# A change to a kernel

A Trainium2 kernel in raw Bass. Each change is traced through the code before it is run; then its result is given, and at the end why.

## The inputs

From the reference program:

~~~python
kernel_name = 'mk_xattn_ffn_d1_seqx_r2_817f7c'
~~~

The reference program's inputs, by name, type and shape:

~~~text
x: float32 [4, 1024, 512]
ctx_1024: float32 [4, 1024, 512]
L0_ffn_W_r: float32 [512, 512]
L0_ffn_W_k: float32 [512, 512]
L0_ffn_W_v: float32 [512, 512]
L0_ffn_mu_r: float32 [512]
L0_ffn_mu_k: float32 [512]
~~~

## The kernel

This version passes the check below. Parts that the changes do not touch are left out, as marked.

~~~python
import concourse.bass as bass
from concourse import mybir
from contextlib import ExitStack
FP32 = mybir.dt.float32
BF16 = mybir.dt.bfloat16
FP16 = mybir.dt.float16
FP8 = mybir.dt.float8e5
FP8E4 = mybir.dt.float8e4
U8 = mybir.dt.uint8
FP32R = mybir.dt.float32r
ALU = mybir.AluOpType
ACT = mybir.ActivationFunctionType
B, N, C = 4, 1024, 512
P = 128
KC = C // P
JT = N // P
SEG, W = P // B, N * B // P
SKEW = 3
LV = SEG // JT
PADR = SKEW * (LV - 1)
ROWS = N + PADR
TB = 64
NT = 1120
NBLK = -(-NT // TB)
LEN = [min(TB, NT - TB * k) for k in range(NBLK)]
RING = 2 * TB
HALF = TB // 2
RAW = 4
RR = 8
BIG = 1e30
GAIN = 2.0**113
INSIDE, BESIDE = 120, 36
SPREAD, DIAG, UP = 2.0**-96, 2.0**-116, 2.0**-100
MAGIC = 12582912.0
NTILE = B * N // P
NIB = N // P
GT = 4
NG = NTILE // GT
FT = 2
FW = FT * P
FG = NTILE // FT
GB = JT // FT
assert NT % 2 == 0 and NT - 3 >= N - 1 + SKEW * (SEG - 1) and NBLK % 2 == 0 and N % TB == 0
MAP_AFTER = {(1, 3): (0, 1), (2, 3): (2,), (3, 3): (3,), (4, 2): (4,), (5, 1): (5,), (5, 3): (6,), (6, 2): (7,),
             (7, 0): (8,), (7, 3): (9,)}
PREP = {10: (7, 6), 11: (5, 4), 12: (3, 2), 13: (1, 0)}
WPREP = {14: range(0, 4), 15: range(4, 8), 16: range(8, 12)}
UC = 2
STAGES = tuple(range(N // P - UC, -1, -UC))
UNITS = [(c, b) for c in STAGES for b in range(B)]
EARLY = len(UNITS) - B
STAGE_BLOCK = [P * c // TB for c in STAGES]
LATER = EARLY - B
UNIT_AT = {STAGE_BLOCK[u // B] - 1 - u % B: u for u in range(LATER)}
UNIT_AT.update({STAGE_BLOCK[u // B] - u % B: u for u in range(LATER + 1, EARLY)})
ENDING = 9
BUILD_AFTER = {0: 1, 2: 2, 6: 3}
EBANK = (2, 3, 6, 7)
def pair(buf, r, lo, hi):
    ring = buf.shape[1]
    r %= ring
    if r == ring - 1:
        return buf[:, ring - 1::-(ring - 1), lo:hi]
    return buf[:, r:r + 2, lo:hi]
def pair_down(buf, r):
    r %= buf.shape[1]
    return buf[:, r:r + 2, W - 1::-1]
def dtw_ffn_kernel(nc, x, ctx_in, w_r, w_k, w_v, mu_r, mu_k, out):
    with ExitStack() as es:
        def sb(name, shape, dt=FP32):
            return es.enter_context(nc.sbuf_tensor(name, shape, dt))
        def sem(name):
            return es.enter_context(nc.semaphore(name))
        d_scr = nc.dram_tensor("d_scratch", (B * ROWS + NT - N, N), FP32, kind="Internal").ap()
        ch_scr = nc.dram_tensor("choice_scratch", (NBLK - 2, P, TB * (W + 1)), BF16, kind="Internal").ap()
        cnt_scr = nc.dram_tensor("count_scratch", (2 * P, NT), FP32, kind="Internal").ap()
        part_scr = nc.dram_tensor("part_scratch", (NIB, P, B, 2, C), FP32R, kind="Internal").ap()
        reg_a = sb("reg_a", [P, KC * B * N])
        with nc.sbuf_tensor("reg_b", [P, 30176], FP32) as reg_b:
            pass
        def operand(name, words):
            return sb(name, [P, words], FP32R)
        with nc.sbuf_tensor("before_halves", [P, 4096], FP32), nc.sbuf_tensor("halves", [P, 8 * C], FP32R) as halves:
            halves = halves.rearrange("p (a q c) -> p a q c", a=4, q=2)
        wT = [operand("w_high_part", 3 * KC * C), operand("w_low_part", 3 * KC * C)]
        slot = [operand("slot0", 4 * UC * C), operand("slot1", 4 * UC * C)]
        xk = [operand("xk_high", KC * FW), operand("xk_low", KC * FW)]
        kact = [operand("kact_high", KC * FW), operand("kact_low", KC * FW)]
        xr = [operand("xr_high", KC * FW), operand("xr_low", KC * FW)]
        sb("above", [P, 30176 - 6 * KC * C - 8 * UC * C - 6 * KC * FW])
        xk, kact, xr = ([t.rearrange("p (k t) -> p k t", k=KC) for t in x] for x in (xk, kact, xr))
        wT = [t.rearrange("p (m k c) -> p m k c", m=3, k=KC) for t in wT]
# ... lines 93 to 101 left out
        magic = sb("magic", [P, 3])
# ... lines 103 to 121 left out
        padm = sb("padm", [P, NT - N], BF16)
# ... lines 123 to 125 left out
        etmp = sb("etmp", [P, 4, C])
        def part(region, at, size, pattern=None, dt=FP32, **dims):
            a = region[:, at:at + size]
            if dt != FP32:
                a = a.bitcast(dt)
            return a.rearrange(pattern, **dims) if pattern else a
        filler = iota1[:, 0:C // 2].bitcast(BF16)
        xnT = part(reg_a, 0, KC * B * N, "p (k t) -> p k t", k=KC)
        acc = part(reg_a, 0, NTILE * C, "p (n c) -> p n c", n=NTILE)
# ... lines 135 to 140 left out
        raw = part(reg_b, 16512, RAW * TB * W // 2, "p (t w) -> p t w", FP16, t=RAW * TB)
        raw_bytes = part(reg_b, 16512, RAW * TB * W // 2, "p (t w z) -> p t w z", FP8, t=RAW * TB, w=W)
        raw_up, raw_leaves = raw_bytes[:, :, :, 0], raw_bytes[:, :, :, 1]
        choice = part(reg_b, 20608, RING * (W + 1) // 2, "p (t w) -> p t w", BF16, t=RING)
# ... lines 145 to 153 left out
        at = 6 * KC * C + 8 * UC * C + 6 * KC * FW
# ... lines 155 to 159 left out
        sig = [etmp[:, 2], etmp[:, 3]]
        sqj = work[:, 0:C]
        dist = work[:, :]
        mix = etmp[:, 0:2, :].rearrange("p a (k t) -> p (a k) t", t=FW)
        ps = [es.enter_context(nc.psum_tensor(f"ps{n}", [P, 512], FP32)) for n in range(8)]
# ... lines 165 to 183 left out
        aa_ready = sem("aa_ready")
        dve_step = sem("dve_step")
        d_in_psum = sem("d_in_psum")
        d_taken = sem("d_taken")
        d_staged = sem("d_staged")
        level_written = [sem(f"level_written{g}") for g in range(JT)]
        level_loaded = [sem(f"level_loaded{g}") for g in range(JT)]
        d_written = [sem(f"d_written{a}") for a in range(4)]
        d_loaded = [sem("d_loaded0"), sem("d_loaded1")]
        late_loaded = sem("late_loaded")
        fwd_block = sem("fwd_block")
        choice_mapped = sem("choice_mapped")
        choice_written = [sem("choice_written0"), sem("choice_written1")]
        choice_loaded = [sem("choice_loaded0"), sem("choice_loaded1")]
        halves_high = sem("halves_high")
        halves_in_psum = sem("halves_in_psum")
        halves_low = sem("halves_low")
        halves_written = [sem(f"halves_written{a}") for a in range(4)]
        w_in_psum = sem("w_in_psum")
        w_high = sem("w_high")
        w_rest = sem("w_rest")
        w_split = sem("w_split")
        bwd_block = sem("bwd_block")
        bwd_half = sem("bwd_half")
        bwd_ending = sem("bwd_ending")
# ... lines 209 to 223 left out
        late_pm_ready = sem("late_pm_ready")
# ... lines 225 to 234 left out
        mix_high = sem("mix_high")
        mix_split = sem("mix_split")
# ... lines 237 to 243 left out
        v_in_psum = sem("v_in_psum")
        rv_ready = sem("rv_ready")
        y_ready = sem("y_ready")
        y_written = sem("y_written")
        x_level = x.rearrange("b (g p) c -> g p b c", p=P)
        x_h = x.rearrange("b (g q p) c -> (b g) p q c", q=GT, p=P)
        out_h = out.rearrange("b (g q p) c -> (b g) p q c", q=FT, p=P)
# ... lines 251 to 253 left out
        TURN_BANK = (4, 5, 7)
        TURN_X = {g: GT * (g + (g > 0)) for g in range(JT)}
        TURN_CTX = {n: GT if n == 0 else GT * (JT + n) for n in range(NIB)}
        JOBS = JT + 2 * B * (NIB - 1)
        def written(n, h, b):
            o = 2 * B * (n - 1) + B * h + b
            return d_written[o % 4], 16 * (o // 4 + 1)
        def skewed(stage, b):
            return bass.AP(cnt_scr.tensor, SEG * b * NT + SKEW * (SEG - 1) + P * STAGES[stage] + 1,
                           [[NT - SKEW, SEG], [P * NT - 1, 2], [1, P * UC]])
        LATE = P + SKEW * SEG // 2
        def rows_needed(k):
            return min((TB * k + LEN[k] - 1) // P, NIB - 1)
        def lanes_from(b, lane, t, lanes, steps):
            q = SEG - 1 - lane
            return bass.AP(d_scr.tensor, (PADR + ROWS * b + t - SKEW * q) * N + W * q,
                           [[SKEW * N - W, lanes], [N, steps], [1, W]])
        block = es.enter_context(nc.Block())
        @block.sync
        def _(sp):
            def load_x(g):
                sp.dma_start(xs[g], x_level[g]).then_inc(x_loaded[g], 16)
            def load_ctx(n):
                if n >= 2:
                    sp.wait_ge(turned_in_psum, TURN_CTX[n - 2] + B)
                    sp.wait_ge(aa_ready, B * (n - 1))
                sp.dma_start(ctxn[n % 2], ctx_h[n]).then_inc(ctx_loaded[n % 2], 16)
            def load_level(g):
                sp.wait_ge(level_written[g], 16)
                for k in range(2):
                    t = max(TB * k, SKEW * LV * g)
                    if t >= TB * (k + 1):
                        continue
                    first = k == 0 or t > TB
                    for b in range(B):
                        lane = SEG - LV * (g + 1)
                        sp.dma_start(dring[SEG * b + lane:SEG * b + lane + LV, k, t - TB * k:TB, 0:W],
                                     lanes_from(b, lane, t, LV, TB * (k + 1) - t))\
                          .then_inc(level_loaded[g] if first else d_loaded[1], 16)
            load_x(0)
            load_ctx(0)
# ... lines 295 to 309 left out
            for k in range(2, NBLK):
# ... lines 311 to 323 left out
                else:
                    for b in range(B):
                        sp.wait_ge(*written(n, 0, b))
                        sp.wait_ge(*written(n, 1, b))
                        sp.dma_start(dring[SEG * b:SEG * b + SEG, k % 2, 0:LEN[k], 0:W],
                                     lanes_from(b, 0, TB * k, SEG, LEN[k])).then_inc(d_loaded[k % 2], 16)
                while at < min(NIB - 1, n + 3):
                    at += 1
# ... lines 332 to 345 left out
            for g in range(NG):
                sp.dma_start(acc[:, GT * g:GT * g + GT], x_h[g]).then_inc(x_again[g], 16)
            def load_choice(k):
                sp.dma_start(choice[:, TB * (k % 2):TB * (k % 2) + TB, :].rearrange("p t w -> p (t w)"), ch_scr[k])\
                  .then_inc(choice_loaded[k % 2], 16)
            sp.wait_ge(choice_written[0], 16 * (NBLK // 2 - 1))
            sp.wait_ge(choice_written[1], 16 * (NBLK // 2 - 1))
            sp.wait_ge(fwd_block, NBLK + 1)
            for k in reversed(range(NBLK)):
                i = NBLK - 1 - k
                sp.wait_ge(bwd_block, i + 1)
                if k >= 2:
                    load_choice(k - 2)
                sp.wait_ge(cnt_rounded, i + 1)
                sp.dma_start(cnt_h[:, :, TB * k:TB * k + LEN[k]], cnt[:, k % 2, :, 0:LEN[k]])\
                  .then_inc(cnt_written[k % 2], 16)
                if k in STAGE_BLOCK:
                    stage = STAGE_BLOCK.index(k)
                    sp.wait_ge(cnt_written[1], 16 * (i // 2 + 1))
                    sp.wait_ge(cnt_written[0], 16 * ((i + 1) // 2))
                    if stage:
                        sp.wait_ge(path_in_psum, stage)
                    for b in range(B if stage < len(STAGES) - 1 else B // 2):
                        sp.dma_start(cun[SEG * b:SEG * b + SEG], skewed(stage, b)).then_inc(cun_loaded, 16)
            for g in range(FG):
                sp.wait_ge(y_ready, FT * (g + 1))
                sp.dma_start(out_h[g], acc[:, FT * g:FT * g + FT]).then_inc(y_written, 16)
            sp.wait_ge(y_written, 16 * FG)
        @block.gpsimd
        def _(pool):
            steps = [0]
            def after(ins):
                steps[0] += 1
                ins.then_inc(pool_chain, 1)
                pool.wait_ge(pool_chain, steps[0])
            after(pool.memset(ident[:, :], 0.0))
            after(pool.affine_select(out=ident[:, :], in_=ident[:, :], compare_op=ALU.not_equal, fill=1.0,
                                     base=0, pattern=[[-1, P]], channel_multiplier=1))
            after(pool.iota(iota1[:, :], pattern=[[1, N]], base=1, channel_multiplier=0,
                            allow_small_or_imprecise_dtypes=True))
            after(pool.memset(tiny[:, :], 1e-34))
            after(pool.memset(one[:, :], 1.0))
            after(pool.tensor_copy(identw[:, :], ident[:, :]))
            after(pool.memset(sel[:, :, :], 1.0))
            after(pool.affine_select(out=sel[:, :, :], in_=sel[:, :, :], compare_op=ALU.is_ge, fill=0.0,
                                     base=0, pattern=[[-3, B], [0, P]], channel_multiplier=1))
            after(pool.affine_select(out=sel[:, :, :], in_=sel[:, :, :], compare_op=ALU.is_ge, fill=0.0,
                                     base=2, pattern=[[3, B], [0, P]], channel_multiplier=-1))
            pool.memset(eps[:, :], 1e-5).then_inc(const_ready, 1)
            after(pool.memset(dring[:, :, :, :], 0.0))
# ... lines 396 to 398 left out
            pool.dma_start(d_scr[B * ROWS:B * ROWS + NT - N].rearrange("i c -> (i c)").rearrange("(p c) -> p c", p=P),
                           dring[:, 0, 0:(NT - N) * N // P // W, 0:W]).then_inc(pad_written, 16)
            after(pool.memset(rrow[:, :, :], BIG))
            for b in range(B):
# ... lines 403 to 421 left out
            for g in range(JT):
# ... lines 423 to 429 left out
                after(pool.tensor_copy(bs[:, a, :, 1], bbr[:, a]))
                after(pool.tensor_tensor(bs[:, a, :, 2], bbr[:, a], bs[:, a, :, 1], ALU.subtract))
                pool.sem_inc(bs_ready, 1)
            pool.wait_ge(turned_in_psum, TURN_X[5] + GT)
            after(pool.memset(part(reg_b, 22720, 2 * pitch), 0.0))
            after(pool.memset(beside[:, :, 1], BESIDE))
            r = NT % RING
            after(pool.memset(ring[:, r, 1:W + 2], GAIN))
            for b in range(B):
                q = ring[SEG * b:SEG * b + SEG, r, W + 1:W + 2]
                after(pool.affine_select(out=q, in_=q, compare_op=ALU.not_equal, fill=-GAIN, base=1 - SEG,
                                         pattern=[[0, 1]], channel_multiplier=1))
            after(pool.memset(choice[:, :, W:W + 1], 0.0))
            pool.sem_inc(zero_ready, 1)
            def load_parts(u):
                c, b = UNITS[u]
                if u >= EARLY + 2:
                    pool.wait_ge(exp_in_psum, JT * (u - EARLY - 1))
                elif u >= 2:
                    pool.wait_ge(early_in_psum, JT * (u - 1))
                pool.dma_start(parts[u % 2], part_scr[c:c + UC, :, b].rearrange("i p q c -> p i q c"))\
                  .then_inc(parts_loaded[u % 2], 16)
            for a in range(4):
                pool.wait_ge(halves_written[a], 16 * NIB)
            pool.wait_ge(fwd_block, NBLK + 1)
            pool.wait_ge(choice_mapped, NBLK - 2)
            load_parts(0)
            load_parts(1)
            for u in range(EARLY):
                if u >= 1:
                    load_parts(u + 1)
                if u % B == B - 1 and u < LATER:
                    pool.wait_ge(cun_loaded, 16 * B * (u // B + 2))
                tile = JT * UNITS[u][1]
                for h in range(2):
                    if u < B:
                        pool.wait_ge(x_again[tile // GT + h], 16)
                    pool.wait_ge(early_taken, JT * u + 4 * h + 4)
                    if u:
                        pool.wait_ge(early_added[h], 16 * u)
                    pool.dma_start(acc[:, tile + 4 * h:tile + 4 * h + 4], estage[h],
                                   accum_op=ALU.add).then_inc(early_added[h], 16)
            load_parts(EARLY + 1)
            def low_mix(g, m, dst):
                for h in range(2):
                    n = 4 * g + 2 * m + h
                    pool.wait_ge(mix_high, n + 1)
                    pool.tensor_tensor(dst[1][:, 2 * h:2 * h + 2], mix[:, 2 * h:2 * h + 2],
                                       dst[0][:, 2 * h:2 * h + 2].bitcast(FP32), ALU.subtract).then_inc(mix_split, 1)
            low_mix(0, 0, xk)
            low_mix(0, 1, xr)
            for g in range(FG):
                for h in range(2):
                    n = 2 * g + h
                    pool.wait_ge(k_high, n + 1)
                    pool.tensor_tensor(kact[1][:, 2 * h:2 * h + 2], krelu[h].rearrange("p (k t) -> p k t", t=FW),
                                       kact[0][:, 2 * h:2 * h + 2].bitcast(FP32), ALU.subtract).then_inc(k_ready, 1)
                if g + 1 < FG:
                    low_mix(g + 1, 0, xk)
                    low_mix(g + 1, 1, xr)
                if g in (2, 6):
                    load_parts(EARLY + 2 + g // 4)
        @block.scalar
        def _(act):
            def first_deviation(g):
                act.wait_ge(stats_ready, g + 1)
                if g >= 4:
                    act.wait_ge(xn_ready, GT * (g - 3))
                act.activation(sd[:, g % 4], mv[:, g % 4, :, 1], ACT.Sqrt, bias=eps[:, 0:1]).then_inc(sd_ready, 1)
            def take_turned(q, dst):
                act.wait_ge(turned_in_psum, q + 1)
                act.activation(dst, ps[TURN_BANK[q % 3]][:, :].rearrange("p (k t) -> p k t", k=KC), ACT.Copy)\
                   .then_inc(turned, 1)
            def row_squares(n):
                act.wait_ge(ctx_loaded[n % 2], 16 * (n // 2 + 1))
                if n >= 2:
                    act.wait_ge(d_taken, JT + 2 * B * (n - 2))
                for b in range(B):
                    if B * n + b:
                        act.wait_ge(aa_ready, B * n + b)
                    act.activation(sqj, ctxn[n % 2][:, b], ACT.Square, accum_out=aa[:, n % 2, b:b + 1])\
                        .then_inc(aa_ready, 1)
            def take_level(g):
                for b in range(B):
                    take_turned(TURN_X[g] + b, xnT[:, :, N * b + P * g:N * b + P * g + P])
            def take_rows(n):
                if n >= 2:
                    act.wait_ge(d_in_psum, JT + 2 * B * (n - 2))
                for b in range(B):
                    take_turned(TURN_CTX[n] + b, ctxT[n % 2][:, :, P * b:P * b + P])
            def column_terms(g):
                act.wait_ge(bbt_in_psum, g + 1)
                act.activation(bbT[:, P * g:P * g + P], ps[6][0:3 * B, 0:P], ACT.Copy, scale=-0.5).then_inc(bbt_ready, 1)
            def level_out(g):
                if g >= 2:
# ... lines 525 to 532 left out
                act.wait_ge(d_taken, g + 1)
                act.activation(dst, dst, ACT.Sqrt, bias=tiny[:, 0:1]).then_inc(d_staged, 1)
                act.wait_ge(d_staged, g + 1)
                act.dma_start(d_h[PADR:PADR + P, :, P * g:P * g + P], dst.rearrange("p (b c) -> p b c", b=B))\
                   .then_inc(level_written[g], 16)
            def distances_out(n, h, b):
                o = 2 * B * (n - 1) + B * h + b
                if o < 4:
                    act.wait_ge(level_written[JT - 2 + o // 2], 16)
                else:
                    act.wait_ge(d_written[o % 4], 16 * (o // 4))
                act.wait_ge(aa_ready, B * (n + 1))
                dst = dstage[:, o % 4]
                act.wait_ge(d_in_psum, JT + o + 1)
                act.activation(dst, ps[(JT + o) % 4][:, :], ACT.Relu, bias=aa[:, n % 2, b:b + 1], scale=-2.0)\
                   .then_inc(d_taken, 1)
                act.wait_ge(d_taken, JT + o + 1)
                act.activation(dst, dst, ACT.Sqrt, bias=tiny[:, 0:1]).then_inc(d_staged, 1)
                act.wait_ge(d_staged, JT + o + 1)
                act.dma_start(d_h[PADR + P * n:PADR + P * n + P, b, C * h:C * h + C], dst)\
                   .then_inc(d_written[o % 4], 16)
            def map_choices(k):
                act.wait_ge(fwd_block, k + 2)
                if k >= 2:
                    act.wait_ge(choice_written[k % 2], 16 * (k // 2))
                act.activation(choice[:, TB * (k % 2):TB * (k % 2) + LEN[k], 0:W],
                               raw[:, TB * (k % RAW):TB * (k % RAW) + LEN[k], :], ACT.Relu, bias=magic[:, 2:3],
                               scale=SPREAD).then_inc(choice_mapped, 1)
                if k < NBLK - 2:
                    act.wait_ge(choice_mapped, k + 1)
                    act.dma_start(ch_scr[k], choice[:, TB * (k % 2):TB * (k % 2) + TB, :]
                                  .rearrange("p t w -> p (t w)")).then_inc(choice_written[k % 2], 16)
            act.wait_ge(const_ready, 1)
            act.activation(minus[:, :], ident[:, :], ACT.Copy, scale=-1.0).then_inc(minus_ready, 1)
            first_deviation(0)
            first_deviation(1)
            take_level(0)
            first_deviation(2)
            take_rows(0)
# ... lines 572 to 595 left out
            def split_rows(c):
# ... lines 597 to 599 left out
                for b in range(B):
                    if q >= B:
                        act.wait_ge(halves_written[b], 16 * (q // B))
                    act.activation(halves[:, b, 0], ctxn[c % 2][:, b], ACT.Copy).then_inc(halves_high, 1)
                for b in range(B):
                    act.wait_ge(halves_in_psum, q + b + 1)
                    act.activation(halves[:, b, 1], ps[6 + b % 2][:, :], ACT.Copy).then_inc(halves_low, 1)
                    act.wait_ge(halves_low, q + b + 1)
                    act.dma_start(part_scr[c, :, b].bitcast(FP32), halves[:, b].bitcast(FP32)).then_inc(halves_written[b], 16)
            def split_weights(n):
                at = (slice(None), n // KC, slice(None), slice(P * (n % KC), P * (n % KC) + P))
                bank = ps[6 + n % 2][:, :].rearrange("p (k t) -> p k t", k=KC)
                act.wait_ge(w_in_psum, n + 1)
                act.activation(wT[0][at], bank, ACT.Copy).then_inc(w_high, 1)
                act.wait_ge(w_rest, n + 1)
                act.activation(wT[1][at], bank, ACT.Copy).then_inc(w_split, 1)
            for k in range(10, NBLK):
                for c in PREP.get(k, ()):
# ... lines 618 to 625 left out
            def after(ins):
                steps[0] += 1
                ins.then_inc(dist_step, 1)
                act.wait_ge(dist_step, steps[0])
            def path_part(u, i, step):
                b = u % B
                if step == 0:
                    after(act.activation(dist, iota1[:, :], ACT.Abs, bias=path[:, 0, i, b:b + 1], scale=2.0))
                elif step == 1:
                    after(act.activation(dist, dist, ACT.Relu, bias=path[:, 1, i, b:b + 1]))
                else:
                    act.activation(pm[u % 2][:, i], dist, ACT.Relu, bias=one[:, 0:1], scale=-1.0).then_inc(pm_ready, 1)
                    act.wait_ge(pm_ready, UC * u + i + 1)
            def take_early(u, m):
                q = JT * u + m
                if u and m % 4 == 0:
                    act.wait_ge(early_added[m // 4], 16 * u)
                act.wait_ge(early_in_psum, q + 1)
                act.activation(estage[m // 4][:, m % 4], ps[EBANK[m % 4]][:, :], ACT.Copy).then_inc(early_taken, 1)
            for k in reversed(range(NBLK)):
# ... lines 646 to 652 left out
                m = n if k else HALF
                act.activation(hist[:, k % 2, 0:m], ring_bytes[:, at:at + m, 1:W + 1], ACT.Copy).then_inc(hist_ready, 1)
                u = UNIT_AT.get(k)
                more = u is not None and u % B < B - 1
# ... lines 657 to 664 left out
                act.activation(cmid[:, :, 0:n], ps[k % 2][:, 0:2 * n].rearrange("p (t q) -> p q t", q=2), ACT.Identity,
                               bias=magic[:, 0:1], scale=1.0 / INSIDE).then_inc(cnt_taken, 1)
                if i >= 2:
                    act.wait_ge(cnt_written[k % 2], 16 * (i // 2))
# ... lines 669 to 691 left out
            for a in range(2):
                act.wait_ge(cnt_written[a], 16 * (NBLK // 2))
            act.wait_ge(path_in_psum, len(STAGES) - 1)
            for b in range(B // 2, B):
                act.dma_start(cun[SEG * b:SEG * b + SEG], skewed(len(STAGES) - 1, b)).then_inc(cun_loaded, 16)
            def deviation(g):
                act.wait_ge(stats2_ready, g + 1)
                if g >= 2:
                    act.wait_ge(xn2_ready, FT * (g - 1))
                act.activation(sd[:, g % 4, 0:FT], mv[:, g % 4, 0:FT, 1], ACT.Sqrt, bias=eps[:, 0:1])\
                    .then_inc(sd2_ready, 1)
            def take_transposes(g):
                act.wait_ge(border_ready, g + 1)
                for n in range(FT * g, FT * g + FT):
                    act.wait_ge(t2_in_psum, n + 1)
                    act.activation(xT[:, :, 1 + P * (n % FT):1 + P * (n % FT) + P],
                                   ps[2 + n % 2][:, :].rearrange("p (k t) -> p k t", k=KC), ACT.Copy)\
                       .then_inc(t2_ready, 1)
            def high_mix(g, m, dst):
                if g:
                    act.wait_ge(r_in_psum if m else k_in_psum, FT * g)
                for h in range(2):
                    n = 4 * g + 2 * m + h
                    act.wait_ge(mix_ready, 2 * (n + 1))
                    act.activation(dst[0][:, 2 * h:2 * h + 2], mix[:, 2 * h:2 * h + 2], ACT.Copy).then_inc(mix_high, 1)
            def sigmoid(n):
                act.wait_ge(r_in_psum, n + 1)
                if n >= 2:
                    act.wait_ge(y_ready, n - 1)
                act.activation(sig[n % 2], ps[6][:, :], ACT.Sigmoid).then_inc(sig_ready, 1)
            deviation(0)
            take_transposes(0)
# ... lines 724 to 726 left out
            for g in range(FG):
                for h in range(2):
                    n = 2 * g + h
                    act.wait_ge(k_in_psum, n + 1)
                    if g:
                        act.wait_ge(k_ready, n - 1)
                    act.activation(krelu[h], ps[4 + h][:, :], ACT.Relu).then_inc(k_relu_done, 1)
                    act.wait_ge(k_relu_done, n + 1)
                    act.activation(krelu[h], krelu[h], ACT.Square).then_inc(k_squared, 1)
                    act.wait_ge(k_squared, n + 1)
                    if g:
                        act.wait_ge(v_in_psum, FT * g)
                    act.activation(kact[0][:, 2 * h:2 * h + 2], krelu[h].rearrange("p (k t) -> p k t", t=FW), ACT.Copy)\
                       .then_inc(k_high, 1)
# ... lines 741 to 750 left out
        def _(pe):
            def busy(n, bank):
                for _ in range(n):
                    pe.matmul(ps[bank][:, :], identw[:, :], filler, start=True, stop=True)
            def turn(q, src):
                if q >= 3:
                    pe.wait_ge(turned, q - 2)
                for k in range(KC):
                    last = pe.transpose(ps[TURN_BANK[q % 3]][:, P * k:P * k + P], src[:, P * k:P * k + P], ident[:, :])
                last.then_inc(turned_in_psum, 1)
            def turn_level(g, tiles):
                for b in tiles:
                    pe.wait_ge(xn_ready, GT * g + b + 1)
                    turn(TURN_X[g] + b, xs[g][:, b])
            def turn_rows(n):
                pe.wait_ge(ctx_loaded[n % 2], 16 * (n // 2 + 1))
                for b in range(B):
                    turn(TURN_CTX[n] + b, ctxn[n % 2][:, b])
            def level_terms(g):
                pe.wait_ge(bs_ready, g + 1)
                if g:
                    pe.wait_ge(bbt_ready, g)
                pe.matmul(ps[6][0:3 * B, 0:P], bs[:, g % 2].rearrange("p b j -> p (b j)"), identw[:, :], start=True, stop=True)\
                  .then_inc(bbt_in_psum, 1)
# ... lines 775 to 788 left out
            def distances(n, h, b):
                q = JT + 2 * B * (n - 1) + B * h + b
                pe.wait_ge(d_taken, q - 3)
                for k in range(KC):
                    pe.matmul(ps[q % 4][:, :], ctxT[n % 2][:, k, P * b:P * b + P],
                              xnT[:, k, N * b + C * h:N * b + C * h + C], start=(k == 0), stop=False)
                pe.matmul(ps[q % 4][:, :], sel[:, b, :], bbT[:, C * h:C * h + C], start=False, stop=True)\
                  .then_inc(d_in_psum, 1)
# ... lines 797 to 843 left out
            def row_counts(stage):
                pe.wait_ge(cun_loaded, 16 * B * (stage + 1))
                if stage:
                    pe.wait_ge(dist_step, 4 * B * (stage - 1) * UC // 2 + stage)
                for q in range(2):
                    for i in range(UC):
# ... lines 850 to 857 left out
            def early_expand(u):
                c, b = UNITS[u]
                pe.wait_ge(pm_ready, UC * (u + 1))
                pe.wait_ge(parts_loaded[u % 2], 16 * (u // 2 + 1))
                for m in range(JT):
# ... lines 863 to 873 left out
            for k in reversed(range(NBLK)):
# ... lines 875 to 877 left out
                for lo, hi in ((0, n),) if k else ((HALF, TB), (0, HALF)):
# ... lines 879 to 887 left out
                    for j in range(W):
                        cells = hist[:, k % 2, lo:hi, j].unsqueeze(2).broadcast_to([P, hi - lo, 2])
                        last = pe.matmul(sums, identb[:, :], cells, start=False, stop=(j == W - 1))
                last.then_inc(cnt_in_psum, 1)
# ... lines 892 to 897 left out
            busy(16, 5)
            row_counts(len(STAGES) - 1)
            busy(8, 5)
            def expand(g):
                b = g // GB
                u = EARLY + b
                pe.wait_ge(parts_loaded[u % 2], 16 * (u // 2 + 1))
                for n in range(FT * g, FT * g + FT):
                    if n >= 2:
                        pe.wait_ge(xmid_ready, n - 1)
                    j = P * (n % JT)
                    for i in range(UC):
                        pe.wait_ge(late_pm_ready, UC * (b + (n >= 2 * FT)) + i + 1)
                        for h in range(2):
                            last = pe.matmul(ps[n % 2][:, :], pm[u % 2][:, i, j:j + P], parts[u % 2][:, i, h],
                                             start=(i == 0 and h == 0), stop=(i == UC - 1 and h == 1))
                    last.then_inc(exp_in_psum, 1)
            def transposes(g):
                for n in range(FT * g, FT * g + FT):
                    pe.wait_ge(xn2_ready, n + 1)
                    if n >= 2:
                        pe.wait_ge(t2_ready, n - 1)
                    for k in range(KC):
                        last = pe.transpose(ps[2 + n % 2][:, P * k:P * k + P], xn2[:, n % FT, P * k:P * k + P],
                                            ident[:, :])
                    last.then_inc(t2_in_psum, 1)
            def product(dst, a, at_a, b, at_b):
                terms = [(i, j, c) for c in range(KC) for i, j in ((0, 0), (0, 1), (1, 0))]
                for i, j, c in terms:
                    last = pe.matmul(dst, a[i][at_a(c)], b[j][at_b(c)], start=((i, j, c) == terms[0]),
                                     stop=((i, j, c) == terms[-1]))
                return last
            every = slice(None)
            pe.wait_ge(cnt_rounded, NBLK)
            pe.wait_ge(early_taken, JT * EARLY)
            pe.wait_ge(path_ready, 1)
# ... lines 934 to 939 left out
            for g in range(FG):
                pe.wait_ge(mix_split, 4 * g + 2)
                for h in range(2):
                    if g:
                        pe.wait_ge(k_relu_done, 2 * (g - 1) + h + 1)
                    for q in range(2):
                        m = P * (2 * h + q)
                        last = product(ps[4 + h][:, FW * q:FW * q + FW], wT, lambda c: (every, 1, c, slice(m, m + P)),
                                       xk, lambda c: (every, c))
                    last.then_inc(k_in_psum, 1)
                if g + 1 < FG:
                    transposes(g + 1)
                if g + 2 < FG:
                    expand(g + 2)
                pe.wait_ge(mix_split, 4 * g + 4)
                for n in range(FT * g, FT * g + FT):
                    t = P * (n % FT)
                    if n:
                        pe.wait_ge(sig_ready, n)
                    product(ps[6][:, :], xr, lambda c: (every, c, slice(t, t + P)),
                            wT, lambda c: (every, 0, c)).then_inc(r_in_psum, 1)
                    pe.wait_ge(k_ready, 2 * (g + 1))
                    if n:
                        pe.wait_ge(rv_ready, n)
                    product(ps[7][:, :], kact, lambda c: (every, c, slice(t, t + P)),
                            wT, lambda c: (every, 2, c)).then_inc(v_in_psum, 1)
        @block.vector
        def _(dve):
            steps = [0]
            def after(ins):
                steps[0] += 1
                ins.then_inc(dve_step, 1)
                dve.wait_ge(dve_step, steps[0])
            def stats(src, g, tiles, ready):
                for q in range(tiles):
                    last = dve.bn_stats(stat[:, q], src[:, q])
                after(last)
                for q in range(tiles):
                    last = dve.bn_aggr(mv[:, g % 4, q], stat[:, q])
                after(last)
                dve.sem_inc(ready, 1)
            def normalise(dst, src, g, tiles, sd_sem, ready):
                dve.wait_ge(sd_sem, g + 1)
                after(dve.reciprocal(rstd[:, g % 4, 0:tiles], sd[:, g % 4, 0:tiles]))
                for q in range(tiles):
                    dve.tensor_scalar(dst[:, q], src[:, q], mv[:, g % 4, q, 0:1], rstd[:, g % 4, q:q + 1],
                                      ALU.subtract, ALU.mult).then_inc(ready, 1)
            def split_squares(g):
                a = g % 2
                col = bb[:, GT * g:GT * g + GT]
                after(dve.tensor_tensor(bbq[:, a], rstd[:, g % 4], rstd[:, g % 4], ALU.mult))
                dve.scalar_tensor_tensor(col, mv[:, g % 4, :, 1], float(C), bbq[:, a], ALU.mult, ALU.mult)\
                   .then_inc(bb_ready, 1)
# ... lines 993 to 1001 left out
            dve.wait_ge(mu_loaded, 32)
            after(dve.tensor_scalar(omu[:, :, :], mu[:, :, :], -1.0, 1.0, ALU.mult, ALU.add))
            dve.wait_ge(zero_ready, 1)
            dve.sem_clear(dve_step)
            for t in range(NT):
                r = t % RR
                k = t // TB
                if t % (SKEW * LV) == 0 and t // (SKEW * LV) < JT:
                    dve.wait_ge(level_loaded[t // (SKEW * LV)], 16 * B)
                if t == TB:
                    dve.wait_ge(d_loaded[1], 16 * B * -(-TB // (SKEW * LV)))
                elif t % TB == 0 and k >= 2:
                    dve.wait_ge(d_loaded[k % 2], 16 * B * (k // 2 + (k % 2 * -(-TB // (SKEW * LV)) or 1)))
                if t == LATE:
                    dve.wait_ge(late_loaded, 16 * B)
                if t:
                    dve.wait_ge(dve_step, 4 * t - 1)
                if t % TB == 2 and k >= RAW:
                    dve.wait_ge(choice_mapped, k - RAW + 1)
                if t % TB == 3:
                    dve.sem_inc(fwd_block, 1)
                dve.tensor_tensor(mrow[:, r, 0:W], rrow[:, (r - 1) % RR, 1:W + 1], rrow[:, (r - 1) % RR, 0:W],
                                  ALU.min).then_inc(dve_step, 1)
                dve.stream_shuffle(rrow[:, (r + 2) % RR, 0:1], rrow[:, (r - 1) % RR, W + 1:W + 2],
                                   list(range(1, SEG)) + [0]).then_inc(dve_step, 1)
                dve.wait_ge(dve_step, 4 * t + 1)
                dve.tensor_tensor_scan(rrow[:, r, 1:W + 2], mrow[:, r, :], dring[:, k % 2, t % TB, :],
                                       rrow[:, r, 0:1], ALU.min, ALU.add).then_inc(dve_step, 1)
                if t % 2 == 0:
                    dve.tensor_tensor(pair_down(raw_up, t - 2), pair(rrow, r - 3, 1, W + 1),
                                      pair(rrow, r - 3, 0, W), ALU.is_lt, saturate=False).then_inc(dve_step, 1)
                else:
                    dve.tensor_tensor(pair_down(raw_leaves, t - 3), pair(mrow, r - 3, 0, W),
                                      pair(rrow, r - 3, 0, W), ALU.is_le, saturate=False).then_inc(dve_step, 1)
            dve.wait_ge(dve_step, 4 * NT)
            dve.sem_inc(fwd_block, 1)
            dve.sem_clear(dve_step)
            for a in range(2):
                k = NBLK - 2 + a
                rows = choice[:, TB * a:TB * a + LEN[k], 0:W]
                dve.wait_ge(choice_mapped, k + 1)
                dve.tensor_tensor(rows, rows, padm[:, TB * a:TB * a + LEN[k]].unsqueeze(2).broadcast_to([P, LEN[k], W]),
                                  ALU.max).then_inc(dve_step, 1)
            dve.wait_ge(dve_step, 2)
            dve.wait_ge(zero_ready, 2)
            dve.sem_clear(dve_step)
            for t in reversed(range(NT)):
                k, i = t // TB, NT - 1 - t
                if i:
                    dve.wait_ge(dve_step, 2 * i - 1)
                if i and t % TB == TB - 1:
                    if k < NBLK - 2:
                        dve.wait_ge(choice_loaded[k % 2], 16 * ((NBLK - 1 - k) // 2))
                    dve.sem_inc(bwd_block, 1)
                if t == HALF - 1:
                    dve.sem_inc(bwd_half, 1)
                if t == ENDING:
                    dve.sem_inc(bwd_ending, 1)
                if t % TB == TB - 1 and k < NBLK - 2:
                    dve.wait_ge(hist_ready, NBLK - 2 - k)
                dve.tensor_tensor_scan(ring_out[:, t % RING, 1:W + 2], choice[:, t % RING, :],
                                       ring[:, (t + 1) % RING, 1:W + 2], ring[:, (t + 1) % RING, 0:1],
                                       ALU.max, ALU.mult).then_inc(dve_step, 1)
                dve.stream_shuffle(ring[:, (t - 1) % RING, 0:1], ring[:, (t + 1) % RING, W + 1:W + 2],
                                   [SEG - 1] + list(range(SEG - 1))).then_inc(dve_step, 1)
            dve.wait_ge(dve_step, 2 * NT)
            dve.sem_inc(bwd_block, 1)
            dve.sem_clear(dve_step)
            steps[0] = 0
            dve.wait_ge(path_in_psum, len(STAGES))
            dve.wait_ge(pm_ready, UC * EARLY)
            after(dve.tensor_copy(path[:, :, :, :],
                                  ps[4][:, 0:2 * UC * B].rearrange("p (q i b) -> p q i b", q=2, i=UC)))
            dve.sem_inc(path_ready, 1)
            built = [0]
            def build(b, lo, hi):
                if b < 2:
                    dve.wait_ge(early_in_psum, JT * (EARLY + b - 1))
                else:
                    dve.wait_ge(exp_in_psum, JT * (b - 1))
                for i in range(UC):
                    if built[0]:
                        dve.wait_ge(late_pm_ready, built[0])
                    built[0] += 1
                    after(dve.tensor_scalar(tpre[:, lo:hi], iota1[:, lo:hi], path[:, 1, i, b:b + 1], None, ALU.is_ge))
                    dve.scalar_tensor_tensor(pm[(EARLY + b) % 2][:, i, lo:hi], iota1[:, lo:hi], path[:, 0, i, b:b + 1],
                                             tpre[:, lo:hi], ALU.is_le, ALU.mult).then_inc(late_pm_ready, 1)
            def mid(g):
                if g % GB == 0:
                    for h in range(2):
                        dve.wait_ge(early_added[h], 16 * (EARLY - B + g // GB + 1))
                for n in range(FT * g, FT * g + FT):
                    dve.wait_ge(exp_in_psum, n + 1)
                    dve.tensor_tensor(acc[:, n], acc[:, n], ps[n % 2][:, :], ALU.add)\
                       .then_inc(xmid_ready, 1)
                dve.wait_ge(xmid_ready, FT * (g + 1))
                stats(acc[:, FT * g:FT * g + FT], g, FT, stats2_ready)
            def mid_norm(g):
                if g == 0:
                    for h in range(2):
                        dve.wait_ge(early_added[h], 16 * EARLY)
                if g:
                    dve.wait_ge(t2_in_psum, FT * g)
                normalise(xn2, acc[:, FT * g:FT * g + FT], g, FT, sd2_ready, xn2_ready)
            def border(g):
                if g % GB == 0:
                    after(dve.memset(xT[:, :, 0:1], 0.0))
                else:
                    after(dve.tensor_copy(xT[:, :, 0:1], xT[:, :, FW:FW + 1]))
                dve.sem_inc(border_ready, 1)
            def token_shift(g, k):
                m = 1 - k
                dve.wait_ge(t2_ready, FT * (g + 1))
                if 2 * g + k:
                    dve.wait_ge(mix_split, 4 * g + 2 * k)
                for c in range(KC):
                    dve.tensor_scalar(mix[:, c], xT[:, c, 0:FW], omu[:, m, c:c + 1], None, ALU.mult)\
                       .then_inc(mix_half, 1)
                for c in range(KC):
                    dve.wait_ge(mix_half, KC * (2 * g + k) + c + 1)
                    dve.scalar_tensor_tensor(mix[:, c], xT[:, c, 1:FW + 1], mu[:, m, c:c + 1], mix[:, c],
                                             ALU.mult, ALU.add).then_inc(mix_ready, 1)
                dve.wait_ge(mix_ready, KC * (2 * g + k + 1))
            def output(n):
                dve.wait_ge(sig_ready, n + 1)
                dve.wait_ge(v_in_psum, n + 1)
                dve.tensor_tensor(sig[n % 2], ps[7][:, :], sig[n % 2], ALU.mult).then_inc(rv_ready, 1)
                dve.wait_ge(rv_ready, n + 1)
                dve.tensor_tensor(acc[:, n], acc[:, n], sig[n % 2], ALU.add).then_inc(y_ready, 1)
            build(0, 0, 2 * FW)
            mid(0)
            mid_norm(0)
            border(0)
            token_shift(0, 0)
            token_shift(0, 1)
            border(1)
            mid(1)
            mid_norm(1)
            build(0, 2 * FW, N)
            for g in range(FG):
                if g + 1 < FG:
                    token_shift(g + 1, 0)
                if g + 2 < FG:
                    mid(g + 2)
                output(FT * g)
                if g + 2 < FG:
                    mid_norm(g + 2)
                if g + 1 < FG:
                    token_shift(g + 1, 1)
                if g + 2 < FG:
                    border(g + 2)
                output(FT * g + 1)
                if g in BUILD_AFTER:
                    build(BUILD_AFTER[g], 0, N)
_INS = ["x", "ctx_1024", "L0_ffn_W_r", "L0_ffn_W_k", "L0_ffn_W_v", "L0_ffn_mu_r", "L0_ffn_mu_k"]
def kernel(**inputs):
# ... lines 1158 to 1163 left out
    for name in _INS:
        a = _np.ascontiguousarray(inputs[name])
        arrays[f"in_{name}"] = a
        args.append(nc.dram_tensor(f"in_{name}", a.shape, _mybir.dt.from_np(a.dtype), kind="ExternalInput").ap())
    out = nc.dram_tensor("out_y", (4, 1024, 512), _mybir.dt.float32, kind="ExternalOutput").ap()
# ... lines 1169 to 1171 left out
~~~

## The check

Each version is built for the chip and then run in the instruction-level simulator with its race detector on. The run must end, and the outputs must be finite and agree with the reference within bounds. A version can fail by a data race, a semaphore race, a deadlock, NaN or inf, wrong values, a read of memory that it has not written, or a refusal by the build. The simulator fills memory that was never written with NaN and refuses most reads of bytes that still belong to an earlier tile. The race detector takes semaphore waits and drains, with what follows from them, as order. Queue order serves between TensorE's matmuls and transposes, except in the row-tile case below; on another engine it does not order a compute instruction's write after an earlier compute instruction's read, whatever the distance. It also counts as data races, when nothing orders them, two engines on one PSUM bank and 32-partition quadrant, reads included; two matmuls from different row tiles of one tiling mode into one bank and quadrant; and two Pool instructions in which different Q7 cores both read or both write the same 16 partitions, the cores being counted from each operand's start partition. A wait on an engine's compute instruction covers its earlier compute instructions. Most reads of SBUF or PSUM bytes last written under another tensor's name are refused, padding included.

## Change 1, to the kernel above

~~~diff
--- before.py
+++ after.py
@@ -25,6 +25,7 @@
 LEN = [min(TB, NT - TB * k) for k in range(NBLK)]
 RING = 2 * TB
 HALF = TB // 2
+TIP = 8
 RAW = 4
 RR = 8
 BIG = 1e30
@@ -56,6 +57,7 @@
 ENDING = 9
 BUILD_AFTER = {0: 1, 2: 2, 6: 3}
 EBANK = (2, 3, 6, 7)
+VALUES = ((7, 0, C),), ((7, 0, C // 2), (5, C // 2, C))
 def pair(buf, r, lo, hi):
     ring = buf.shape[1]
     r %= ring
@@ -193,6 +195,9 @@
         late_loaded = sem("late_loaded")
         fwd_block = sem("fwd_block")
         choice_mapped = sem("choice_mapped")
+        fwd_tip = sem("fwd_tip")
+        tip_below = sem("tip_below")
+        padded = sem("padded")
         choice_written = [sem("choice_written0"), sem("choice_written1")]
         choice_loaded = [sem("choice_loaded0"), sem("choice_loaded1")]
         halves_high = sem("halves_high")
@@ -367,10 +372,14 @@
                         sp.wait_ge(path_in_psum, stage)
                     for b in range(B if stage < len(STAGES) - 1 else B // 2):
                         sp.dma_start(cun[SEG * b:SEG * b + SEG], skewed(stage, b)).then_inc(cun_loaded, 16)
-            for g in range(FG):
+            for g in range(FG - 1):
                 sp.wait_ge(y_ready, FT * (g + 1))
                 sp.dma_start(out_h[g], acc[:, FT * g:FT * g + FT]).then_inc(y_written, 16)
-            sp.wait_ge(y_written, 16 * FG)
+            for q, lo, hi in ((0, 0, C), (1, 0, C // 2), (1, C // 2, C)):
+                n = NTILE - FT + q
+                sp.wait_ge(y_ready, n + 1 + (lo > 0))
+                sp.dma_start(out_h[FG - 1, :, q, lo:hi], acc[:, n, lo:hi]).then_inc(y_written, 16)
+            sp.wait_ge(y_written, 16 * (FG + 2))
         @block.gpsimd
         def _(pool):
             steps = [0]
@@ -449,6 +458,11 @@
                     pool.wait_ge(early_in_psum, JT * (u - 1))
                 pool.dma_start(parts[u % 2], part_scr[c:c + UC, :, b].rearrange("i p q c -> p i q c"))\
                   .then_inc(parts_loaded[u % 2], 16)
+            pool.wait_ge(choice_mapped, NBLK - 1)
+            for b in range(B):
+                q = choice[SEG * b:SEG * b + SEG, 0:TB, 0:W]
+                pool.affine_select(out=q, in_=q, compare_op=ALU.is_ge, fill=UP, base=SKEW * (SEG - 1) - 1,
+                                   pattern=[[-1, TB], [0, W]], channel_multiplier=-SKEW).then_inc(padded, 1)
             for a in range(4):
                 pool.wait_ge(halves_written[a], 16 * NIB)
             pool.wait_ge(fwd_block, NBLK + 1)
@@ -470,13 +484,13 @@
                     pool.dma_start(acc[:, tile + 4 * h:tile + 4 * h + 4], estage[h],
                                    accum_op=ALU.add).then_inc(early_added[h], 16)
             load_parts(EARLY + 1)
-            def low_mix(g, m, dst):
-                for h in range(2):
+            def low_mix(g, m, dst, halves=range(2)):
+                for h in halves:
                     n = 4 * g + 2 * m + h
                     pool.wait_ge(mix_high, n + 1)
                     pool.tensor_tensor(dst[1][:, 2 * h:2 * h + 2], mix[:, 2 * h:2 * h + 2],
                                        dst[0][:, 2 * h:2 * h + 2].bitcast(FP32), ALU.subtract).then_inc(mix_split, 1)
-            low_mix(0, 0, xk)
+            low_mix(0, 0, xk, range(1))
             low_mix(0, 1, xr)
             for g in range(FG):
                 for h in range(2):
@@ -552,11 +566,19 @@
                 act.dma_start(d_h[PADR + P * n:PADR + P * n + P, b, C * h:C * h + C], dst)\
                    .then_inc(d_written[o % 4], 16)
             def map_choices(k):
+                lo = 0
+                if k == NBLK - 1:
+                    lo = LEN[k] - TIP
+                    act.wait_ge(fwd_tip, 1)
+                    act.wait_ge(choice_written[k % 2], 16 * (k // 2))
+                    act.activation(choice[:, TB * (k % 2):TB * (k % 2) + lo, 0:W],
+                                   raw[:, TB * (k % RAW):TB * (k % RAW) + lo, :], ACT.Relu, bias=magic[:, 2:3],
+                                   scale=SPREAD).then_inc(tip_below, 1)
                 act.wait_ge(fwd_block, k + 2)
                 if k >= 2:
                     act.wait_ge(choice_written[k % 2], 16 * (k // 2))
-                act.activation(choice[:, TB * (k % 2):TB * (k % 2) + LEN[k], 0:W],
-                               raw[:, TB * (k % RAW):TB * (k % RAW) + LEN[k], :], ACT.Relu, bias=magic[:, 2:3],
+                act.activation(choice[:, TB * (k % 2) + lo:TB * (k % 2) + LEN[k], 0:W],
+                               raw[:, TB * (k % RAW) + lo:TB * (k % RAW) + LEN[k], :], ACT.Relu, bias=magic[:, 2:3],
                                scale=SPREAD).then_inc(choice_mapped, 1)
                 if k < NBLK - 2:
                     act.wait_ge(choice_mapped, k + 1)
@@ -907,7 +929,7 @@
                         pe.wait_ge(xmid_ready, n - 1)
                     j = P * (n % JT)
                     for i in range(UC):
-                        pe.wait_ge(late_pm_ready, UC * (b + (n >= 2 * FT)) + i + 1)
+                        pe.wait_ge(late_pm_ready, UC * (b + (n >= FT) + (n >= 2 * FT)) + i + 1)
                         for h in range(2):
                             last = pe.matmul(ps[n % 2][:, :], pm[u % 2][:, i, j:j + P], parts[u % 2][:, i, h],
                                              start=(i == 0 and h == 0), stop=(i == UC - 1 and h == 1))
@@ -961,8 +983,9 @@
                     pe.wait_ge(k_ready, 2 * (g + 1))
                     if n:
                         pe.wait_ge(rv_ready, n)
-                    product(ps[7][:, :], kact, lambda c: (every, c, slice(t, t + P)),
-                            wT, lambda c: (every, 2, c)).then_inc(v_in_psum, 1)
+                    for bank, lo, hi in VALUES[n == NTILE - 1]:
+                        product(ps[bank][:, lo:hi], kact, lambda c: (every, c, slice(t, t + P)),
+                                wT, lambda c: (every, 2, c, slice(lo, hi))).then_inc(v_in_psum, 1)
         @block.vector
         def _(dve):
             steps = [0]
@@ -1020,6 +1043,8 @@
                     dve.wait_ge(choice_mapped, k - RAW + 1)
                 if t % TB == 3:
                     dve.sem_inc(fwd_block, 1)
+                if t == NT - TIP + 3:
+                    dve.sem_inc(fwd_tip, 1)
                 dve.tensor_tensor(mrow[:, r, 0:W], rrow[:, (r - 1) % RR, 1:W + 1], rrow[:, (r - 1) % RR, 0:W],
                                   ALU.min).then_inc(dve_step, 1)
                 dve.stream_shuffle(rrow[:, (r + 2) % RR, 0:1], rrow[:, (r - 1) % RR, W + 1:W + 2],
@@ -1036,11 +1061,14 @@
             dve.wait_ge(dve_step, 4 * NT)
             dve.sem_inc(fwd_block, 1)
             dve.sem_clear(dve_step)
-            for a in range(2):
-                k = NBLK - 2 + a
-                rows = choice[:, TB * a:TB * a + LEN[k], 0:W]
-                dve.wait_ge(choice_mapped, k + 1)
-                dve.tensor_tensor(rows, rows, padm[:, TB * a:TB * a + LEN[k]].unsqueeze(2).broadcast_to([P, LEN[k], W]),
+            at = TB * ((NBLK - 1) % 2)
+            for lo, hi in ((0, LEN[-1] - TIP), (LEN[-1] - TIP, LEN[-1])):
+                rows = choice[:, at + lo:at + hi, 0:W]
+                if lo:
+                    dve.wait_ge(choice_mapped, NBLK)
+                else:
+                    dve.wait_ge(tip_below, 1)
+                dve.tensor_tensor(rows, rows, padm[:, TB + lo:TB + hi].unsqueeze(2).broadcast_to([P, hi - lo, W]),
                                   ALU.max).then_inc(dve_step, 1)
             dve.wait_ge(dve_step, 2)
             dve.wait_ge(zero_ready, 2)
@@ -1057,6 +1085,8 @@
                     dve.sem_inc(bwd_half, 1)
                 if t == ENDING:
                     dve.sem_inc(bwd_ending, 1)
+                if t == TB * (NBLK - 1) - 1:
+                    dve.wait_ge(padded, B)
                 if t % TB == TB - 1 and k < NBLK - 2:
                     dve.wait_ge(hist_ready, NBLK - 2 - k)
                 dve.tensor_tensor_scan(ring_out[:, t % RING, 1:W + 2], choice[:, t % RING, :],
@@ -1124,15 +1154,20 @@
                 dve.wait_ge(mix_ready, KC * (2 * g + k + 1))
             def output(n):
                 dve.wait_ge(sig_ready, n + 1)
-                dve.wait_ge(v_in_psum, n + 1)
-                dve.tensor_tensor(sig[n % 2], ps[7][:, :], sig[n % 2], ALU.mult).then_inc(rv_ready, 1)
-                dve.wait_ge(rv_ready, n + 1)
-                dve.tensor_tensor(acc[:, n], acc[:, n], sig[n % 2], ALU.add).then_inc(y_ready, 1)
-            build(0, 0, 2 * FW)
+                for q, (bank, lo, hi) in enumerate(VALUES[n == NTILE - 1]):
+                    dve.wait_ge(v_in_psum, n + q + 1)
+                    dve.tensor_tensor(sig[n % 2][:, lo:hi], ps[bank][:, lo:hi], sig[n % 2][:, lo:hi],
+                                      ALU.mult).then_inc(rv_ready, 1)
+                    dve.wait_ge(rv_ready, n + q + 1)
+                    dve.tensor_tensor(acc[:, n, lo:hi], acc[:, n, lo:hi], sig[n % 2][:, lo:hi], ALU.add).then_inc(y_ready, 1)
+            build(0, 0, FW)
             mid(0)
             mid_norm(0)
             border(0)
+            build(0, FW, 2 * FW)
             token_shift(0, 0)
+            dve.wait_ge(mix_high, 2)
+            dve.tensor_tensor(xk[1][:, 2:4], mix[:, 2:4], xk[0][:, 2:4].bitcast(FP32), ALU.subtract).then_inc(mix_split, 1)
             token_shift(0, 1)
             border(1)
             mid(1)
~~~

### Trace

**Step 1. Hunks in order.**
- Constants `TIP = 8` and `VALUES`: one entry (bank 7, 0..C), or two (bank 7 low half, bank 5 high half).
- New semaphores `fwd_tip`, `tip_below`, `padded`.
- Sync: the last group's output DMA is split in three; final wait is 16*(FG+2).
- Pool: four `affine_select` on `choice[..., 0:TB, 0:W]`; `low_mix(0,0)` does only h=0.
- Scalar: `map_choices(17)` is split into two activations.
- Tensor: `expand` waits on other `late_pm_ready` values; the last value product is split over banks 7 and 5.
- Vector: `fwd_tip` increment; the pad `max` covers only block 17; wait on `padded`; `output` loops over `VALUES`; `build(0, ...)` is cut in two; the h=1 subtraction into `xk[1]` moves here.

**Step 2. Constants.** SEG=32, W=32, NT=1120, NBLK=18, LEN[16]=64, LEN[17]=32, NTILE=32, FG=16, FT=2, FW=256, EARLY=12.

**Step 3. Is `fwd_tip` early?** The first activation of `map_choices(17)` reads raw rows 64..87 of the ring, times 1088..1111. `raw_up` for 1110,1111 is written at t=1112 (`pair_down(raw_up, t - 2)`), `raw_leaves` for 1110,1111 at t=1113 (`t - 3`). The fourth increment of t=1113 brings `dve_step` to 4456. At t=1115 the loop waits for 4*1115-1=4459 before `dve.sem_inc(fwd_tip, 1)`, so both bytes are complete. Later writes go to rows 1112 and up, at t=1114 onward, so no write meets the read. The block rule at `t % TB == 3` has the same offset of 3.

**Step 4. The choice rows written there.** The lower activation writes `choice[64:88]` after `choice_written[1]` reaches 128, the eight DMAs of odd blocks 1..15. The tip writes 88..95 after `fwd_block` 19. The Vector engine takes 64..87 after `tip_below` 1 and 88..95 after `choice_mapped` 18. The pads are `padm[64:88]` and `padm[88:96]`, within its 96 columns. Two increments meet `wait_ge(dve_step, 2)`. Rows 1118 and 1119 hold older raw bytes, as before, and are u=94,95, at or above 93 on every lane, hence padded throughout.

**Step 5. Does the Pool mask equal the old maximum?** Row index is t - 3q with q = 31 - lane, so a cell at t = 1024+u is padding when u >= 3q. The select keeps where 92 - u - 3*lane >= 0, which is u <= 3q-1, and fills `UP` elsewhere. The lane counts from the slice start, as in the earlier `ring` select with base `1 - SEG`. The old code took max(choice, `padm`), whose filling is left out. With byte pattern 0x3C, the mapped up value is near 60/1024 of 2**-96, that is 0.9375 of 2**-100, below `UP`; this leans on `magic[:, 2]`, which is not printed. Under that reading the maximum gives `UP` too. The pattern [[-1,64],[0,32]] matches the operand, in bf16 in SBUF, legal for Pool.

**Step 6. Ordering of the Pool selects.** They wait for `choice_mapped` 17. `map_choices(k)` increments it once each for k=0..16, and the split adds only `tip_below`, so 17 means block 16 is mapped. The removed Vector wait at 17 is replaced by `padded` 4 at t=1087, whose scan reads slot 63, the first row of this block read backwards. Afterwards SP overwrites rows 0..63 only after `bwd_block` 2, raised at t=1023. The `bwd_block` increment at t=1087 comes before the `padded` wait, but of SP's choice loads it releases only `load_choice(15)`, into rows 64..127. Slots 64..95 were used before that.

**Step 7. Q7 cores.** The Trainium skill's GPSIMD page says consecutive Pool instructions are no barrier between cores. The four selects touch disjoint partitions. The earlier memset of column W is closed by `after` and is disjoint in bytes. Later, `low_mix(0,0)` writes `xk_low` words 21504..22015, which share 21504..21663 with choice rows 0..63, with another core counting. Between them stand `padded`, the Vector backward pass, `mix_ready` and `mix_high`; that is a semaphore chain.

Does Pool's new wait stall anything? Its next work already waited for `fwd_block` 19, so no engine needs it earlier.

**Step 8. `build` counts.** Increments are 2 per build: 0..255 → 2, 256..511 → 4, 512..1023 → 6, then builds 1, 2, 3 → 8, 10, 12. `expand` waits: n=0,1 → 1,2; n=2,3 → 3,4; n=4..7 → 5,6; n=8 → 7,8; n=16 → 9,10; n=24 → 11,12. Columns for n=0,1 are 0..255 and for n=2,3 256..511. All match.

Deadlock? If the unprinted Tensor lines put `expand(1)` before `transposes(0)`, Tensor waits for 3,4. Before that build Vector needs `exp_in_psum` 2, `sd2_ready` 1 and `early_added`; none needs `transposes(0)`. `border_ready` also goes out before it. `tpre` is held by the `late_pm_ready` wait on `built[0]`. The second build writes pm columns that `expand(0)` does not read. A `tpre` alias with xn2 or xT is improbable: `build(1, 0, N)` runs its full range with those live.

**Step 9. Moved subtraction.** Vector waits for `mix_high` 2, raised by `high_mix(0,0)` from `mix_ready` 4, which `token_shift(0,0)` gives. The exact call is among omitted Scalar lines, but Pool formerly needed the same value before `token_shift(0,1)` could go on. `mix_split` reaches 2 only with one Pool and one Vector increment: Pool's next needs `mix_high` 3, hence `token_shift(0,1)`, which waits for 2 itself. So Tensor's wait at 2 cannot be met by a wrong increment, and 4 follows from `low_mix(0,1)`.
The write covers words 22016..22527, old choice rows 64 and up. Those were last read by Vector scans, closed by `dve_step` 2*NT, and last loaded by DMAs covered by `choice_loaded`. Vector then overwrites `mix` in `token_shift(0,1)` after the wait at 2, which covers its own read and Pool's; Scalar's read is covered by `mix_high` 2. Both inputs start at partition 0.

**Step 10. Last value tile.** For n=31 Tensor makes products in `ps[7][:, 0:256]` and `ps[5][:, 256:512]`, raising `v_in_psum` to 32 and 33. Bank 5 was last read by Scalar's `krelu[1]` Relu for g=15; Tensor waited for `k_ready` 32, which follows that. Bank 7 waits for `rv_ready` 31. While Vector reads bank 7, Tensor writes bank 5, another bank. `first_mm` on bank 5 meets no open group. The slices of wT are 256 wide, and `lo, hi` are used inside the same trip.
Vector waits for 32 then 33, and `rv_ready` 32, 33; halves of `sig` and `acc` are disjoint. `y_ready` ends at 33.

**Step 11. Output DMAs.** Groups 0..14 are 15 DMAs. Then tile 30 waits for 31, tile 31 low for 32, high for 33. Total 18 DMAs, 288 = 16*(16+2). The low DMA reads acc columns 0..255 while Vector writes 256..511. Every output byte is written.

**Step 12. Weighing.** No fault emerged. The riskiest new access is the Pool rewrite of block 16's choices beside the Scalar and Vector engines; `dve.wait_ge(padded, B)` at t=1087 and `pool.wait_ge(choice_mapped, NBLK - 1)` close it. The leftover doubt is in omitted `padm` and Scalar/Tensor prologue lines. The forecast is a pass.

Verdict before the run: it passes the check (chance of passing: 89 in 100).

### Result

The version passed the check. It also gave the right result on a Trainium2 chip.

## Why change 1 passed

A near version failed with a data race:

~~~text
PsumBankConflict: PSUM bank conflict (core 0): DVE READ(ps7) and the earlier PE WRITE(ps7) both use PSUM bank 7, partitions 0-31, and nothing orders them: the earlier instruction is PE instruction #3839 and engine DVE is only synchronized with PE instructions through #3827.
Prior Instruction I-7986 :  PE Matmult out=[dt.float32@ps7_set+256:[[512, 128], [1, 256]]] in=[dt.float32r@w_high_part_set+5888:[[6144, 128], [1, 256]], dt.float32r@kact_low_set+896:[[1024, 128], [1, 128]]] start_tensor_calc=False stop_tensor_calc=True tile_size=(128, 128) tile_position=(0, 0)  update:S[v_in_psum]++1
[cut]
~~~

From that version to this one:

~~~diff
--- before.py
+++ after.py
@@ -58,4 +58,5 @@
 BUILD_AFTER = {0: 1, 2: 2, 6: 3}
 EBANK = (2, 3, 6, 7)
+VALUES = ((7, 0, C),), ((7, 0, C // 2), (5, C // 2, C))
 def pair(buf, r, lo, hi):
     ring = buf.shape[1]
@@ -983,6 +984,6 @@
                     if n:
                         pe.wait_ge(rv_ready, n)
-                    for lo, hi in ((0, C),) if n < NTILE - 1 else ((0, C // 2), (C // 2, C)):
-                        product(ps[7][:, lo:hi], kact, lambda c: (every, c, slice(t, t + P)),
+                    for bank, lo, hi in VALUES[n == NTILE - 1]:
+                        product(ps[bank][:, lo:hi], kact, lambda c: (every, c, slice(t, t + P)),
                                 wT, lambda c: (every, 2, c, slice(lo, hi))).then_inc(v_in_psum, 1)
         @block.vector
@@ -1154,7 +1155,8 @@
             def output(n):
                 dve.wait_ge(sig_ready, n + 1)
-                for q, (lo, hi) in enumerate(((0, C),) if n < NTILE - 1 else ((0, C // 2), (C // 2, C))):
+                for q, (bank, lo, hi) in enumerate(VALUES[n == NTILE - 1]):
                     dve.wait_ge(v_in_psum, n + q + 1)
-                    dve.tensor_tensor(sig[n % 2][:, lo:hi], ps[7][:, lo:hi], sig[n % 2][:, lo:hi], ALU.mult).then_inc(rv_ready, 1)
+                    dve.tensor_tensor(sig[n % 2][:, lo:hi], ps[bank][:, lo:hi], sig[n % 2][:, lo:hi],
+                                      ALU.mult).then_inc(rv_ready, 1)
                     dve.wait_ge(rv_ready, n + q + 1)
                     dve.tensor_tensor(acc[:, n, lo:hi], acc[:, n, lo:hi], sig[n % 2][:, lo:hi], ALU.add).then_inc(y_ready, 1)
~~~

The easiest place to break is the last value tile, n=31. `VALUES` splits it into two products, so that the Vector engine can take columns 0..255 after `v_in_psum` 32 while Tensor still computes columns 256..511.

The near version kept both halves in `ps[7]`. Its message names a DVE read of ps7 against PE #3839, which writes `ps7_set+256`. DVE was synchronized only through #3827, twelve matmuls earlier. One product is 3 × 4 = 12 matmuls, so #3827 ends the first half and #3839 ends the second. The read is likely the first-half multiply, since the message prints no DVE operand. The columns are disjoint, but the bank and quadrant are the same.

The entry `(5, C // 2, C)` moves the second half to bank 5. That bank is free: its last reader is `krelu[1]` at g=15, and `pe.wait_ge(k_ready, 2 * (g + 1))`, 32 there, follows it. Bank 7 is covered by `rv_ready` 31 before and by `v_in_psum` 32 after.

The rule comes from the message and from the Trainium skill's PSUM page, which has disjoint columns of one bank colliding on trn2 as well.

The trace in hindsight. The forecast was right. Step 10 decided it: "While Vector reads bank 7, Tensor writes bank 5, another bank", with `k_ready` 32 and `rv_ready` 31 closing the older uses. Recounted: `dve_step` 4456 and 4459, the `late_pm_ready` values 2 to 12, the overlap 21504..21663, and 18 DMAs for 288.

Step 5 guessed at the unprinted `magic[:, 2]` and `padm`. Step 8 guessed at the order of `expand(1)` and `transposes(0)` and at the place of `tpre`. Step 9 leaned on a left-out Scalar call. The pass settles those doubts for this version and these inputs only.

To carry over. When a PSUM result is split so that another engine reads the first part while TensorE still writes the rest, check that the parts lie in different banks (or quadrants), since disjoint columns do not help. Then check that a wait covers the new bank's last reader.
